# A change to a kernel

A Trainium2 kernel in raw Bass. Each change is traced through the code before it is run; then its result is given, and at the end why.

## The inputs

From the reference program:

~~~python
kernel_name = 'mk_seq_preln_d1_jaxref_r8_61decb'
_drawn_inputs = setup_inputs
def setup_inputs(seed: int=0):
    np.random.seed(seed)
    _w = jnp.asarray
    def _L0_attn_setup():
        import jax, jax.numpy as jnp
        import numpy as np
        import math
        NH, NKV, D = (32, 8, 128)
        def _alibi_slopes(n):
            cp2 = 2 ** math.floor(math.log2(n))
            base = 2.0 ** (-8.0 / cp2)
            slopes = base ** np.arange(1, cp2 + 1, dtype=np.float32)
            if cp2 != n:
                extra_base = 2.0 ** (-4.0 / cp2)
                extra = extra_base ** np.arange(1, 1 + 2 * (n - cp2), 2, dtype=np.float32)
                slopes = np.concatenate([slopes, extra])
            return slopes.astype(np.float32)
        key = jax.random.key(seed)
        k1, k2, k3 = jax.random.split(key, 3)
        B, S, H = (4, 128, 512)
        qkv_out = NH * D + 2 * NKV * D
        return {'hidden_states': jax.random.normal(k1, (B, S, H), jnp.float32) * 0.02, 'w_qkv': jax.random.normal(k2, (H, qkv_out), jnp.float32) * 0.02, 'w_o': jax.random.normal(k3, (NH * D, H), jnp.float32) * 0.02}
    _L0_attn_in = _L0_attn_setup()
    def _L0_ffn_setup():
        import jax, jax.numpy as jnp
        import numpy as np
        IN_F = 512
        OUT_F = 512
        N_CLUSTERS = 64
        THRESHOLD = 0.01
        TEMPERATURE = 0.1
        BATCH, SEQ = (4, 256)
        key = jax.random.key(seed)
        k1, k2, k3, k4, k5 = jax.random.split(key, 5)
        s = 1.0 / np.sqrt(IN_F)
        return {'input': jax.random.normal(k1, (BATCH, SEQ, IN_F), dtype=jnp.float32), 'weight': jax.random.normal(k2, (OUT_F, IN_F), dtype=jnp.float32) * s, 'bias': jax.random.uniform(k3, (OUT_F,), dtype=jnp.float32, minval=-s, maxval=s), 'centroids': jax.random.normal(k4, (N_CLUSTERS, IN_F), dtype=jnp.float32) * s, 'assignments': jax.random.randint(k5, (OUT_F,), 0, N_CLUSTERS, dtype=jnp.int32)}
    _L0_ffn_in = _L0_ffn_setup()
    _d = {'L0_attn_hidden_states': _L0_attn_in['hidden_states'], 'L0_attn_w_qkv': _L0_attn_in['w_qkv'], 'L0_attn_w_o': _L0_attn_in['w_o'], 'L0_ffn_weight': _L0_ffn_in['weight'], 'L0_ffn_bias': _L0_ffn_in['bias'], 'L0_ffn_centroids': _L0_ffn_in['centroids'], 'L0_ffn_assignments': _L0_ffn_in['assignments']}
    _x0 = _d['L0_attn_hidden_states']
    _d['L0_attn_hidden_states'] = jax.random.normal(jax.random.fold_in(jax.random.key(seed), 1), (8, 256, 512), dtype=_x0.dtype)
    del _x0
    return _d
def setup_inputs(seed=0):
    import zlib
    import numpy as np
    out = dict(_drawn_inputs(seed))
    spreads = {}
    factors = {'L0_ffn_bias': 3.354}
    for name, (base, spread) in spreads.items():
        noise = np.random.default_rng([zlib.crc32(name.encode()), seed]).standard_normal(out[name].shape)
        drawn = base * np.exp(spread * noise) if base else spread * noise
        out[name] = jnp.asarray(drawn.astype(out[name].dtype))
    for name, factor in factors.items():
        out[name] = (out[name] * factor).astype(out[name].dtype)
    return out
~~~

## The kernel

This version passes the check below. Parts that the changes do not touch are left out, as marked.

~~~python
from contextlib import ExitStack
import concourse.bass as bass
from concourse import mybir
ALU = mybir.AluOpType
ACT = mybir.ActivationFunctionType
F32 = mybir.dt.float32
F32R = mybir.dt.float32r
BF16 = mybir.dt.bfloat16
I32 = mybir.dt.int32
AX_X = mybir.AxisListType.X
AX_XY = mybir.AxisListType.XY
P = 128
BATCH, SEQ, HID = 8, 256, 512
NH, NKV, D = 32, 8, 128
HPG = NH // NKV
TOK = BATCH * SEQ
TILES = TOK // P
NC = HID // P
UT = 512
QUADS = TOK // UT
TPQ = UT // P
UNITS = NKV * QUADS
QKV_W = (HPG + 2) * D
# ... lines 24 to 27 left out
CLUSTERS = 64
# ... lines 29 to 31 left out
PROJ_OUTS = 6
CHUNKS = 6
PAIRS = 4
# ... lines 35 to 37 left out
BLK = 32
QTILES = 4
def build(nc, x_in, w_qkv, w_o, w_ffn, b_ffn, cents, assign, out):
    ctx = ExitStack()
    with ctx:
        def sem(name):
            return ctx.enter_context(nc.semaphore(name))
        def sb(name, shape, dt, where=ctx):
            return where.enter_context(nc.sbuf_tensor(name, shape, dt))
# ... lines 47 to 65 left out
        raw = sb("raw", [P, 2, QKV_W], F32, att)
        wqkv_hi = sb("wqkv_hi", [P, NC, QKV_W], F32R, att)
        wqkv_lo = sb("wqkv_lo", [P, NC, QKV_W], F32R, att)
        wo_hi = sb("wo_hi", [P, HPG, HID], F32R, att)
        wo_lo = sb("wo_lo", [P, HPG, HID], F32R, att)
        qT_hi = sb("qT_hi", [P, HPG, UT], F32R, att)
        qT_lo = sb("qT_lo", [P, HPG, UT], F32R, att)
# ... lines 73 to 78 left out
        whole = ExitStack()
        ring_whole = sb("ring_whole", [P, RING, 512], F32, whole)
# ... lines 81 to 87 stand in the diff
        bias = sb("bias", [P, HPG, SEQ], F32, att)
        dist = sb("dist", [P, SEQ], F32, att)
# ... lines 90 to 94 left out
        wT_hi, wT_lo = xnT[:, 1, 0], xnT[:, 1, 1]
# ... lines 96 to 100 left out
        w_raw = sb("w_raw", [P, NC, HID], F32, ffn)
        c_raw = sb("c_raw", [P, 2 * NC, CLUSTERS], F32, ffn)
        assigned = sb("assigned", [CLUSTERS, HID], F32, ffn)
        sb("gap", [P, 20 * 256], F32, ffn)
        selected = sb("selected", [P, TILES * HID], F32, ffn)
        cT = sb("cT", [P, NC, 2, CLUSTERS], F32R, ffn)
# ... lines 107 to 114 left out
        ps = ctx.enter_context(nc.psum_tensor("ps", [P, 8, 512], F32))
        PJ = (0, 1)
        TR = (2, 3)
# ... lines 118 to 126 left out
        wc_loaded = sem("wc_loaded")
        bias_loaded = sem("bias_loaded")
        stored = sem("stored")
        pool_step = sem("pool_step")
        pool_marks = sem("pool_marks")
        ident_ready = sem("ident_ready")
        dist_sq = sem("dist_sq")
        raw_split = sem("raw_split")
# ... lines 135 to 140 left out
        qkv_mm = sem("qkv_mm")
# ... lines 142 to 153 left out
        qkv_hi_done = sem("qkv_hi_done")
        pT_hi_done = sem("pT_hi_done")
# ... lines 156 to 162 stand in the diff
        dve_step = sem("dve_step")
        w_last_lo = sem("w_last_lo")
# ... lines 165 to 171 left out
        ln_lo_done = sem("ln_lo_done")
# ... lines 173 to 180 left out
        oT_lo_done = sem("oT_lo_done")
# ... lines 182 to 189 left out
        v_turned = sem("v_turned")
        v_out = sem("v_out")
# ... lines 192 to 198 stand in the diff
        last_step = sem("last_step")
        last_ready = sem("last_ready")
# ... lines 201 to 203 left out
        def first_raw(c):
            at = (QUADS - 1) * TPQ * HID + (c - 2) * QKV_W
            return raw[:, c, :] if c < 2 else acc[:, at:at + QKV_W]
# ... lines 207 to 240 left out
        def out_bank(u, k):
            return (PJ[1], SC[1], PJ[0], SC[0])[k] if isinstance(u, int) and u == UNITS else PJ[k % 2]
        FIRST_SC = (TR[1], SC[0], SC[1], PV[0], PV[1], SC[0])
        def is_first(u):
            return isinstance(u, int) and u == 0
        def is_second(u):
            return isinstance(u, int) and u == 1
# ... lines 248 to 254 stand in the diff
        STORES = ((0, 4), (4, 4), (8, 4), (12, 2), (14, 1))
        def rows(q, j=0, n=TPQ):
            return bass.ds(q * (TPQ * HID) + j * HID, n * HID)
        def ffn_x(p):
            return (x3T_hi, x3T_lo) if p == QUADS - 1 else (x2T_hi, x2T_lo)
        def ln_part(quad, part, j):
            if isinstance(quad, int) and quad == LAST:
                return (x3T_hi, x3T_lo)[part][:, :, j * P:(j + 1) * P]
            if isinstance(quad, int):
                return xnT[:, quad, part, :, j * P:(j + 1) * P]
            flat = xnT[:].rearrange("p q s c t -> p (q s c t)")
            at = quad * (2 * NC * UT) + part * (NC * UT)
# ... lines 267 to 269 left out
        def head_slices(e):
            b, part = e // 3, e % 3
# ... lines 272 to 276 left out
        def chunk_of(c):
            b, part = c // 3, c % 3
# ... lines 279 to 286 left out
        def pv_view(u, k):
# ... lines 288 to 290 left out
            return bank.rearrange("p (i h c) -> p h i c", i=P // BLK, h=HPG)
        def oT_view(u, part, k):
            tile = part[:, k % 3, :]
            if by_tail(u, LAST_CHUNK[k]):
                return tile
            return tile.rearrange("p (h i c) -> p h i c", i=P // BLK, h=HPG)
# ... lines 297 to 299 left out
            return ps[:, LAST_LOGITS, :].rearrange("p (t s c) -> p t s c", t=TPQ, s=2)
        def by_tail(u, c):
# ... lines 302 to 308 stand in the diff
                return vT[:]
            if isinstance(L, int) and L >= 6:
# ... lines 311 to 313 left out
        def _(sp):
            def load_qkv(g, c):
                rows = w_qkv[c * P:(c + 1) * P, :]
                slot, done = first_raw(c), first_loaded[c]
                sp.dma_start(slot[:, 0:HPG * D], rows[:, bass.ds(g * (HPG * D), HPG * D)]).then_inc(done, 16)
                sp.dma_start(slot[:, HPG * D:HPG * D + D], rows[:, bass.ds(g * D + NH * D, D)]).then_inc(done, 16)
                sp.dma_start(slot[:, HPG * D + D:QKV_W], rows[:, bass.ds(g * D + (NH + NKV) * D, D)]).then_inc(done, 16)
            def load_o(g, h):
                rows = w_o[bass.ds(g * (HPG * D) + h * D, D), :]
                sp.dma_start(raw[:, h % 2, 0:HID], rows).then_inc(first_o_loaded[h % 2], 16)
            for t in range(TPQ):
                sp.dma_start(acc[:, t * HID:(t + 1) * HID], x_in[t * P:(t + 1) * P, :]).then_inc(tile_loaded[t], 16)
# ... lines 326 to 332 left out
            for h in range(2):
                sp.wait_ge(raw_split, h + 1)
                load_o(0, h)
            sp.wait_ge(raw_split, NC)
# ... lines 337 to 371 left out
            def last_qkv(g, c):
                sp.wait_ge(raw_split, g * (2 * NC) + c - 1)
                rows = w_qkv[c * P:(c + 1) * P, :]
                kv = rows[:, NH * D:].rearrange("p (a n) -> p a n", a=2)[:, :, bass.ds(g * D, D)]
                sp.dma_start(raw[:, c % 2, 0:HPG * D], rows[:, bass.ds(g * (HPG * D), HPG * D)]).then_inc(last_loaded[c % 2], 16)
                sp.dma_start(raw[:, c % 2, HPG * D:QKV_W].rearrange("p (a n) -> p a n", a=2), kv).then_inc(last_loaded[c % 2], 16)
# ... lines 378 to 408 left out
            for h in range(2, HPG):
                sp.wait_ge(raw_split, NC + h - 1)
# ... lines 411 to 432 left out
            sp.wait_ge(qkv_mm, PROJ_OUTS * (UNITS - QUADS + 1))
            sp.dma_start(w_raw[:], w_ffn.rearrange("(t p) d -> p t d", p=P)).then_inc(wc_loaded, 16)
            sp.dma_start(c_raw[:, 0:NC, :], cents.rearrange("(t p) n -> p t n", p=P)).then_inc(wc_loaded, 16)
            sp.dma_start(assigned[:].bitcast(I32),
                         assign.rearrange("(a n) -> a n", a=1).broadcast_to([CLUSTERS, HID])).then_inc(assign_loaded, 16)
            sp.wait_ge(raw_split, 2 * NC * NKV)
            sp.dma_start(bias_bc[:], b_ffn.rearrange("(a n) -> a n", a=1).broadcast_to([P, HID])).then_inc(bias_loaded, 16)
# ... lines 440 to 442 left out
            last = UNITS - 1
# ... lines 444 to 454 left out
            for t, n in STORES:
                sp.wait_ge(final, t + n)
                sp.dma_start(out[t * P:(t + n) * P, :].rearrange("(t p) d -> p t d", p=P),
                             acc[:, t * HID:(t + n) * HID].rearrange("p (t d) -> p t d", t=n)).then_inc(stored, 16)
            for half in range(2):
                cols = slice(half * (HID // 2), (half + 1) * (HID // 2))
                sp.wait_ge(final, TILES + half)
                sp.dma_start(out[(TILES - 1) * P:, cols], acc[:, (TILES - 1) * HID + cols.start:(TILES - 1) * HID + cols.stop]).then_inc(stored, 16)
            sp.wait_ge(stored, 16 * (len(STORES) + 2))
        @block.gpsimd
        def _(pool):
            pool.sem_inc(pT_lo_done, CHUNKS)
            pool.memset(ident[:], 0.0).then_inc(pool_step, 1)
# ... lines 468 to 470 left out
            pool.iota(dist[:], [[-1, SEQ]], base=P, channel_multiplier=1,
                      allow_small_or_imprecise_dtypes=True).then_inc(pool_step, 1)
            pool.wait_ge(pool_step, 2)
            pool.affine_select(out=ident[:], in_=ident[:], compare_op=ALU.not_equal, fill=1.0, base=0,
                               pattern=[[-1, P]], channel_multiplier=1).then_inc(ident_ready, 1)
# ... lines 476 to 487 stand in the diff
                pool.dma_start(raw[:, c % 2, 0:HPG * D], rows[:, bass.ds(g * (HPG * D), HPG * D)]).then_inc(raw_loaded[c % 2], 16)
                pool.dma_start(raw[:, c % 2, HPG * D:QKV_W].rearrange("p (a n) -> p a n", a=2), kv).then_inc(raw_loaded[c % 2], 16)
            def load_o(g, h):
                pool.dma_start(raw[:, h % 2, 0:HID], w_o[bass.ds(g * (HPG * D) + h * D, D), :]).then_inc(raw_loaded[h % 2], 16)
            def load_after(g, n):
                pool.wait_ge(raw_split, g * (2 * NC) + n + 1)
                if n + 2 < 2 * NC:
                    load_o(g, n + 2 - NC)
                else:
                    load_qkv(g + 1, n + 2 - 2 * NC)
            def split_qkv(g):
                for c in range(NC):
# ... lines 500 to 503 left out
                        pool.wait_ge(raw_loaded[c % 2], g * 64 - 32)
# ... lines 505 to 516 stand in the diff
                                   ALU.subtract).then_inc(pT_lo_done, 1)
            def sum_scores(u, b):
                pool.wait_ge(s_in[b], u * 16 + 16)
                pool.wait_ge(bias_ready, group_count(u))
                by_head = score_tile(b).rearrange("p (i h c) -> p h i c", i=P // BLK, h=HPG)
                pool.tensor_tensor(by_head, by_head, bias[:, :, P:SEQ].rearrange("p h (i c) -> p h i c", c=BLK),
                                   ALU.add).then_inc(scores_summed, 1)
            def pT_lo_first(u):
                pT_lo_part(u, 0)
                sum_scores(u - 1, 1)
                pT_lo_part(u, 1)
                pT_lo_part(u, 2)
            def v_lo_part(u):
                pool.wait_ge(v_hi_done, u + 1)
                pool.tensor_tensor(v_lo[:].rearrange("p t (a e) -> p a t e", a=P // BLK),
                                   vT[:].rearrange("p (a t e) -> p a t e", a=P // BLK, t=TPQ),
                                   v_hi[:].rearrange("p t (a e) -> p a t e", a=P // BLK).bitcast(F32),
                                   ALU.subtract).then_inc(v_lo_done, 1)
            def plain_body(u):
                pT_lo_first(u)
                for c in range(3, CHUNKS):
                    pT_lo_part(u, c)
                v_lo_part(u)
                sum_scores(u, 0)
            def group(g, last):
# ... lines 542 to 544 left out
                pool.sem_inc(pool_marks, 1)
                pool.tensor_scalar(bias[:], bias[:], ALIBI_BASE ** HPG, 1.0, ALU.mult, ALU.mult).then_inc(bias_ready, 1)
                load_after(g, 2)
                load_after(g, 3)
                for c in range(3, CHUNKS):
                    pT_lo_part(u, c)
                v_lo_part(u)
                sum_scores(u, 0)
                pool.wait_ge(wo_mm, g * (4 * QUADS) + 4)
                split_o(g, 0)
# ... lines 555 to 565 stand in the diff
                pT_lo_part(u + 1, 5)
                if not last:
                    load_after(g, 2 * NC - 2)
# ... lines 569 to 574 stand in the diff
                    for c in range(3, CHUNKS):
                        pT_lo_part(u + 3, c)
                    pool.wait_ge(qkv_mm, (g + 1) * (PROJ_OUTS * QUADS))
                    split_qkv(g + 1)
            SETUP = 2 - NC
            pool.wait_ge(ln_ready, TPQ)
            for c in range(NC - 1):
                pool.wait_ge(w_hi_done, c + 1)
                split(first_raw(c), wqkv_hi[:, c, :], wqkv_lo[:, c, :], None)
            pool.wait_ge(raw_split, NC - 1)
            pool.wait_ge(w_last_lo, 1)
            pool.sem_inc(raw_split, 1)
# ... lines 587 to 596 left out
            pool.wait_ge(dist_sq, 3 + HPG)
            pool.sem_inc(bias_ready, 1)
# ... lines 599 to 604 left out
            pool.wait_ge(raw_split, 2 * NC)
            pool.sem_inc(wo_ready, 1)
# ... lines 607 to 617 left out
            pool.wait_ge(qkv_mm, PROJ_OUTS * QUADS)
            split_qkv(1)
            with pool.Fori(1, NKV - 1) as g:
                group(g, False)
            group(NKV - 1, True)
            def with_bias(p, j):
                at = rows(p, j, 1)
                if p < 2:
                    pool.wait_ge(hits_done, p + 1)
                    pool.tensor_scalar(selected[:, at], bias_bc[:], selects(p)[:, j:j + 1], 1.0, ALU.mult,
                                       ALU.mult).then_inc(bias_scaled, 1)
# ... lines 629 to 633 left out
            plain_body(UNITS - 1)
            with_bias(1, 0)
            with_bias(1, 1)
# ... lines 637 to 644 stand in the diff
                    with_bias(p, j)
        @block.scalar
        def _(act):
            act.sem_inc(pT_hi_done, CHUNKS)
            act.sem_inc(oT_hi_done, QTILES)
            act.sem_inc(cl_exp_done, 1)
# ... lines 651 to 653 left out
            def ln_sums(L):
                act.wait_ge(x_loaded[L], 16)
                for j in range(TPQ):
                    ins = act.activation(ring_whole[:, j, :], acc[:, rows(L, j, 1)], ACT.Copy, accum_out=sums[:, j:j + 1])
                ins.then_inc(sums_done, 1)
            def ln_squares(L):
                act.wait_ge(sums_done, 1)
                act.activation(negmean[:], sums[:], ACT.Copy, scale=-1.0 / HID).then_inc(means_done, 1)
                act.wait_ge(means_done, 1)
                for j in range(TPQ):
                    ins = act.activation(ring_whole[:, j, :], acc[:, rows(L, j, 1)], ACT.Square, bias=negmean[:, j:j + 1],
                                         accum_out=squares[:, j:j + 1])
# ... lines 666 to 671 stand in the diff
                act.wait_ge(qkv_mm, u * PROJ_OUTS + i + 1)
                src = ps[:, proj_bank(u, i), :]
                if i == 0:
                    ins = act.activation(kT[:, :, 0, :], src.rearrange("p (t k) -> p t k", t=TPQ), ACT.Copy)
                else:
                    ins = act.activation(qT_hi[:, i - 1, :], src, ACT.Copy, scale=SCALE)
                ins.then_inc(qkv_hi_done, 1)
            def pT_hi_part(u, c):
                act.wait_ge(pv_mm, u * CHUNKS + c - 1)
                if by_tail(u, c):
                    act.wait_ge(tail_pT_mm, c - 2)
                    source = ps[:, TR[c % 2], :]
                else:
                    act.wait_ge(p_in[c], u * 16)
                    source = whole_slot(c)
                act.activation(pT_hi[:, c % 2, :], source, ACT.Copy).then_inc(pT_hi_done, 1)
            def oT_hi_part(u, k):
                act.wait_ge(pv_mm, u * CHUNKS + LAST_CHUNK[k] + 1)
                act.activation(oT_view(u, oT_hi, k), pv_view(u, k), ACT.Copy).then_inc(oT_hi_done, 1)
# ... lines 691 to 696 left out
            def normalise(u, pair):
                act.wait_ge(rinv_done, u * PAIRS + pair + 1)
                b = pair // 2
                last = isinstance(u, int) and u == UNITS - 1 and pair == PAIRS - 1
# ... lines 701 to 707 left out
            def v_hi_part(u):
                act.wait_ge(v_in, u * 16 + (16 + 16 * (P // BLK) if isinstance(u, int) and u == UNITS - 1 else 16))
                act.wait_ge(pv_mm, u * CHUNKS + CHUNKS)
                act.activation(v_hi[:].rearrange("p t (a e) -> p a t e", a=P // BLK),
                               vT[:].rearrange("p (a t e) -> p a t e", a=P // BLK, t=TPQ), ACT.Copy).then_inc(v_hi_done, 1)
            def copy_logits(p):
                act.wait_ge(logitT_mm, p + 1)
                act.activation(logitT[:], ps[:, logit_bank(p), :], ACT.Copy).then_inc(logitT_copied, 1)
# ... lines 716 to 722 left out
            def copy_low():
                act.wait_ge(logit_mm, QUADS)
                act.activation(logitT[:, 0:TPQ * CLUSTERS].rearrange("p (t c) -> p t c", t=TPQ), last_logits()[:, :, 1, :],
                               ACT.Copy).then_inc(low_copied, 1)
# ... lines 727 to 817 left out
            def first_w_hi(c):
                act.wait_ge(first_loaded[c], 48)
                act.activation(wqkv_hi[:, c, :], first_raw(c), ACT.Copy).then_inc(w_hi_done, 1)
# ... lines 821 to 831 left out
            body(0, True, False, 1, 1)
            second_unit(1)
# ... lines 834 to 845 stand in the diff
            exps(u - 1, 3)
            exps(u - 1, 4)
# ... lines 848 to 858 stand in the diff
            oT_hi_part(u, 2)
            ln_root(6)
            oT_hi_part(u, 3)
# ... lines 862 to 873 left out
        def _(dve):
# ... lines 875 to 879 left out
            dve.sem_inc(oT_lo_done, QTILES)
            dve.sem_inc(added, QTILES)
# ... lines 882 to 885 left out
            def ln_var(L):
                if stats_by_act(L):
                    dve.wait_ge(squares_done, 1)
                    dve.tensor_scalar(rs[:, 0, :], squares[:], 1.0 / HID, LN_EPS, ALU.mult, ALU.add).then_inc(var_ready, 1)
                    return
                dve.wait_ge(ln_step, ln_base(L) + 1)
                dve.sem_inc(dve_marks, 1)
# ... lines 893 to 909 left out
            def ln_apply(L, j, quad, u=None):
                if isinstance(u, int) and u == UNITS:
                    dve.wait_ge(tail_pT_mm, 3 if j == 0 else 2)
                elif u is not None and j == 0:
                    dve.wait_ge(p_turned, u * CHUNKS - 3)
                elif u is not None and j < PROB_TILES:
                    dve.wait_ge(p_turned, u * CHUNKS - 1)
                if not (isinstance(L, int) and L == 0):
                    dve.wait_ge(ln_mm, L * TPQ - TPQ + j + 1)
                    if j >= PROB_TILES and not stats_by_act(L) and not (isinstance(L, int) and L >= 6):
                        dve.wait_ge(ln_mm, L * TPQ + 1)
                if stats_by_act(L):
                    dve.tensor_scalar(ln_tile(L, j), acc[:, rows(quad, j, 1)], negmean[:, j:j + 1], rs[:, 5, j:j + 1],
                                      ALU.add, ALU.mult).then_inc(ln_ready, 1)
                else:
                    dve.tensor_scalar(ln_tile(L, j), acc[:, rows(quad, j, 1)], meanvar[:, j, 0:1], rs[:, 5, j:j + 1],
# ... lines 926 to 931 stand in the diff
                dve.wait_ge(qkv_hi_done, u * (PROJ_OUTS - 1) + i + 1)
                src = ps[:, proj_bank(u, i), :]
                if i == 0:
                    ins = dve.tensor_tensor(kT[:, :, 1, :], src.rearrange("p (t k) -> p t k", t=TPQ),
                                            kT[:, :, 0, :].bitcast(F32), ALU.subtract)
                else:
                    ins = dve.scalar_tensor_tensor(qT_lo[:, i - 1, :], src, SCALE, qT_hi[:, i - 1, :].bitcast(F32),
                                                   ALU.mult, ALU.subtract)
                ins.then_inc(qk_lo_done, 1)
            def turn_v(u):
                dve.wait_ge(qkv_mm, u * PROJ_OUTS + PROJ_OUTS)
                dve.wait_ge(v_lo_done, u)
                dve.wait_ge(p_turned, u * CHUNKS)
                dve.transpose(vT[:].rearrange("p (b t e) -> p t b e", b=P // BLK, t=TPQ),
                              ps[:, proj_bank(u, PROJ_OUTS - 1), :].rearrange("p (t b c) -> p t b c", t=TPQ, b=P // BLK)).then_inc(v_turned, 1)
            def turn_scores(u, b):
# ... lines 948 to 953 left out
                dve.transpose(score_tile(b).rearrange("p (j h c) -> p h j c", h=HPG, c=BLK),
                              ps[:, score_bank(u, 3 * b), :].rearrange("p (h r j) -> p h j r", h=HPG, j=P // BLK)).then_inc(keys_turned, 1)
            def turn(v, c):
# ... lines 957 to 964 left out
                if qt == 0:
                    source = score_tile(b).rearrange("p (j h c) -> p h j c", j=P // BLK, h=HPG)
                else:
                    source = prob[:, 1:3, :].rearrange("p t (e k) -> p (t e) k", e=2)[:, :, kt * P:(kt + 1) * P]
                    source = source.rearrange("p h (j c) -> p h j c", c=BLK)
                dve.transpose(whole_slot(c).rearrange("p (j h c) -> p h j c", h=HPG, c=BLK), source).then_inc(p_turned, 1)
            def tail_pT_lo_part(c):
                dve.wait_ge(pT_hi_done, UNITS * CHUNKS + c + 1)
                dve.wait_ge(pv_mm, UNITS * CHUNKS + (1 if c == CHUNKS - 1 else c - CHUNKS + 1))
                dve.tensor_tensor(ring_slot(c), ps[:, TR[c % 2], :], pT_hi[:, c % 2, :].bitcast(F32),
                                  ALU.subtract).then_inc(tail_pT_lo, 1)
            def oT_lo_part(u, k):
                dve.wait_ge(oT_hi_done, u * QTILES + k + 1)
                dve.tensor_tensor(oT_view(u, oT_lo, k), pv_view(u, k), oT_view(u, oT_hi, k).bitcast(F32),
                                  ALU.subtract).then_inc(oT_lo_done, 1)
# ... lines 980 to 983 left out
            def add_bias(u, e):
                b, part = e // 3, e % 3
# ... lines 986 to 991 left out
                dve.wait_ge(s_mm, u * BIASED + 3 * b + part + 2)
                dve.sem_inc(dve_marks, 1)
# ... lines 994 to 1003 left out
            def invert_sums(u, pair):
                dve.wait_ge(exp_done, u * BIASED + (2, 3, 5, 6)[pair])
                at = slice(pair * HPG, (pair + 1) * HPG)
# ... lines 1007 to 1009 left out
            def cluster_bias(p):
# ... lines 1011 to 1014 left out
                dve.tensor_scalar(cl_bias[:], cl_nmax[:], INV_TEMP, None, ALU.mult).then_inc(cl_max_done, 1)
            def cluster_hits(p):
# ... lines 1017 to 1019 left out
                for j in range(TPQ):
# ... lines 1021 to 1026 stand in the diff
                                  cl_exp[:].rearrange("p (t c) -> p c t", c=CLUSTERS), AX_X, ALU.max).then_inc(ffn_step, 1)
                ffn_wait(p, 4)
                dve.sem_inc(hits_done, 1)
            def last_max():
# ... lines 1031 to 1037 left out
                dve.tensor_scalar(cl_bias[:], cl_nmax[:], INV_TEMP, None, ALU.mult).then_inc(cl_max_done, 1)
            def last_cluster_hits():
                dve.wait_ge(cl_exp_done, QUADS + 1)
                dve.tensor_scalar(cl_rinv[:], cl_sum[:], THRESHOLD, None, ALU.mult).then_inc(last_step, 1)
# ... lines 1042 to 1049 left out
                dve.sem_inc(hits_done, 1)
            def dense_part(p, quad, j):
# ... lines 1052 to 1054 left out
                dve.scalar_tensor_tensor(selected[:, at], ps[:, dense_bank(p, j), :], selects(p)[:, j:j + 1], selected[:, at],
                                         ALU.mult, ALU.add).then_inc(dense_out, 1)
            def body(u, proj, attn, L=None, quad=None, source=None, p=None, lag=2):
                for i in range(PROJ_OUTS + lag - 2):
# ... lines 1059 to 1074 left out
                    if proj and i == PROJ_OUTS - 1:
# ... lines 1076 to 1078 left out
                    if attn:
# ... lines 1080 to 1085 left out
                        if i - lag in (1, 2):
                            oT_lo_part(u, i - lag - 1)
                    if L is not None and attn:
                        if i == 1:
                            ln_scale(L)
                            ln_apply(L, 0, source, u)
# ... lines 1092 to 1101 stand in the diff
                            ln_stats_of(L, source, 1)
                        elif i == 1:
                            ln_stats_of(L, source, 2)
                            ln_stats_of(L, source, 3)
                            ln_var(L)
                        elif i == 2:
                            ln_scale(L)
                            ln_apply(L, 0, source)
                        elif i == 3:
                            ln_apply(L, 1, source)
                            ln_apply(L, 2, source)
                        else:
                            if i == 4:
                                ln_apply(L, 3, source)
                            for j in ln_tiles_at(u, i):
                                ln_lo(L, j, quad)
                if is_first(u):
# ... lines 1119 to 1136 left out
                    ln_lo(2, 0, 2)
                    ln_lo(2, 1, 2)
                    turn(u, 2)
# ... lines 1140 to 1149 stand in the diff
                    add_bias(u, 0)
                    add_bias(u, 1)
                    invert_sums(u, 0)
                add_out(u, 1)
                if p is not None:
                    cluster_bias(p)
                    if p == 1:
# ... lines 1157 to 1162 stand in the diff
                    add_bias(u, 1)
                if p == 0:
                    dense_part(p, source, 1)
                if p is not None:
# ... lines 1167 to 1172 left out
                if p == 0:
                    dense_part(p, source, 2)
# ... lines 1175 to 1217 left out
            dve.sem_inc(dense_out, TPQ)
# ... lines 1219 to 1225 left out
            for j in range(TPQ):
                ln_lo(0, j, 0)
            dve.wait_ge(w_hi_done, NC)
            dve.tensor_tensor(wqkv_lo[:, NC - 1, :], first_raw(NC - 1), wqkv_hi[:, NC - 1, :].bitcast(F32),
                              ALU.subtract).then_inc(w_last_lo, 1)
            dve.wait_ge(dist_sqrt, 1)
            step(dve.reciprocal(bias[:, 1, :], bias[:, 0, :]))
            step(dve.tensor_tensor(bias[:, 2, :], bias[:, 1, :], dist[:], ALU.mult))
            step(dve.tensor_tensor(bias[:, 3, :], bias[:, 2, :], bias[:, 0, :], ALU.add))
            dve.tensor_scalar(dist[:], bias[:, 3, :], -0.5, None, ALU.mult).then_inc(dist_ready, 1)
            dve.wait_ge(x_loaded[1], 16)
            body(0, True, False, 1, 1, 1)
            dve.wait_ge(x_loaded[3], 16)
            second_unit(1)
# ... lines 1240 to 1250 stand in the diff
            dve.tensor_scalar(onehot[:], assigned[:], cluster_id[:], None, ALU.is_equal).then_inc(onehot_ready, 1)
            dve.wait_ge(bias_loaded, 16)
            body(UNITS - 2, True, True, 4, 0, 0, 0)
            body(UNITS - 1, True, True, 5, 0, 1, 1)
            u = UNITS
            def finish(t, n):
                at = slice(t * HID, (t + n) * HID)
                mask = ps[:, MASK_BANK, :].bitcast(I32).rearrange("p (a n) -> p a n", a=1).broadcast_to([P, n, HID])
# ... lines 1259 to 1263 left out
            find_max(u - 1, 1)
            dve.wait_ge(added, u * QTILES)
# ... lines 1266 to 1275 stand in the diff
            tail_pT_lo_part(4)
            ln_var(6)
            tail_pT_lo_part(5)
            oT_lo_part(u, 2)
# ... lines 1280 to 1287 left out
            oT_lo_part(u, 3)
            add_and_count(1)
            for j in range(TPQ):
                ln_lo(6, j, 0)
# ... lines 1292 to 1297 left out
            cluster_bias(2)
            for j in range(TPQ):
# ... lines 1300 to 1305 stand in the diff
            dve.wait_ge(sel_mm, 2)
            finish(0, 4)
# ... lines 1308 to 1320 left out
            for half in range(2):
                cols = slice(half * (HID // 2), (half + 1) * (HID // 2))
# ... lines 1323 to 1325 left out
                dve.scalar_tensor_tensor(selected[:, at], ps[:, (PV[1], TR[0])[half], cols], selects(3)[:, 3:4], selected[:, at],
                                         ALU.mult, ALU.add).then_inc(dense_out, 1)
# ... lines 1328 to 1330 left out
        def _(pe):
# ... lines 1332 to 1339 left out
            pe.sem_inc(pv_mm, CHUNKS)
            pe.sem_inc(wo_mm, QTILES)
# ... lines 1342 to 1346 left out
            def ln_transpose(L, j):
                pe.wait_ge(ln_ready, L * TPQ + j + 1)
                if stats_by_act(L):
                    if j == 0:
                        pe.wait_ge(scores_biased, 2)
                    elif j >= 2:
                        pe.wait_ge(ln_lo_done, L * TPQ + j - 1)
                elif not own_banks(L) and j == TPQ - 1:
                    pe.wait_ge(ln_lo_done, L * TPQ + 1)
                for c in range(NC):
                    ins = pe.transpose(ps[:, ln_bank(L, j), c * P:(c + 1) * P], ln_tile(L, j)[:, c * P:(c + 1) * P], ident[:])
                ins.then_inc(ln_mm, 1)
            def project_first():
                pe.wait_ge(ln_hi_done, TPQ)
                x_hi, x_lo = [lambda c, part=part: xnT[:, 0, part, c, :] for part in range(2)]
                cols = (HPG * D, 0)
# ... lines 1363 to 1373 left out
                for i in range(2):
                    for c in range(NC):
                        if i == 0:
# ... lines 1377 to 1393 stand in the diff
                for h in range(HPG):
                    col = (h % 2) * SEQ + kt * P
                    source = prob[:, 1 + h // 2, col:col + P] if qt else prob[:, 0, h * P:(h + 1) * P]
                    ins = pe.transpose(ps[:, TR[c % 2], h * P:(h + 1) * P], source, ident[:])
# ... lines 1398 to 1469 left out
            def dense(p, j, chunks=range(NC)):
                at = slice(j * P, (j + 1) * P)
                n = p * TPQ + j
                if 0 in chunks and n < FFN_TAIL:
                    pe.wait_ge(dense_out, n + 3)
                elif 0 in chunks and p == QUADS - 1 and j < 2:
                    pe.wait_ge(dense_out, n + 1)
                x_hi, x_lo = ffn_x(p)
                for c in chunks:
                    term = ((x_hi[:, c, at], x_lo[:, c, at]), (wT_hi[:, c, :], wT_lo[:, c, :]))
                    ins = three_pass(ps[:, dense_bank(p, j), :], [term], c == 0, c == NC - 1)
                if NC - 1 in chunks:
                    ins.then_inc(dense_mm, 1)
            def body(u, proj, attn, L=None, p=None, lag=2):
                for i in range(PROJ_OUTS + lag - 2):
                    if proj and i < PROJ_OUTS:
                        if i < 2:
                            if attn:
                                pe.wait_ge(added, u * QTILES + i - 1)
                        elif i > 2:
                            pe.wait_ge(qk_lo_done, 4 if is_first(u) and i == PROJ_OUTS - 1 else u * 5 + i - 2)
                        if not is_first(u) or i > 1:
                            project(u, i)
                        elif i == 0:
                            project_first()
                    if attn:
# ... lines 1496 to 1508 stand in the diff
                if attn:
# ... lines 1510 to 1516 left out
                if proj:
                    pe.wait_ge(qk_lo_done, u * 5 + 5)
                    if L is not None and attn:
                        pe.wait_ge(ln_lo_done, L * TPQ + 2)
                    scores_by_key(u, 0)
                if attn:
# ... lines 1523 to 1552 left out
                if attn:
                    pe.wait_ge(added, u * QTILES + 2)
                    project_out(u, 3)
                if p == 0:
                    dense(p, 3)
# ... lines 1558 to 1560 left out
            def second_unit(u):
                project(u, 0)
                ln_transpose(2, 0)
                ln_transpose(2, 1)
                project(u, 1)
                pe.wait_ge(keys_turned, 1)
                project(u, 2)
# ... lines 1568 to 1574 stand in the diff
                pe.wait_ge(keys_turned, 2)
# ... lines 1576 to 1584 stand in the diff
                pe.wait_ge(qk_lo_done, u * 5 + 5)
                project_out(u, 1)
# ... lines 1587 to 1652 left out
            dense(2, 0, (0, 1))
            transpose_logits(2)
            dense(2, 0, (2, 3))
            pe.wait_ge(added, u * QTILES + QTILES)
            for j in range(TPQ):
                ln_transpose(7, j)
            logits_by_token(3)
            dense(2, 1)
            dense(2, 2, (0, 1))
# ... lines 1662 to 1664 left out
                pe.matmul(any_hits, quad_hits[:, p * CLUSTERS:(p + 1) * CLUSTERS], ones[:], start=p == 0, stop=False)
            pe.wait_ge(last_ready, 1)
# ... lines 1667 to 1676 stand in the diff
            dense(3, 1)
            dense(3, 2)
# ... lines 1679 to 1682 left out
def kernel(**inputs):
# ... lines 1684 to 1688 left out
    for name in _INS:
        a = np.ascontiguousarray(inputs[name])
        if name == 'L0_attn_hidden_states':
            a = a.reshape(TOK, HID)
        elif name in ('L0_ffn_weight', 'L0_ffn_centroids'):
# ... lines 1694 to 1700 left out
~~~

## The check

Each version is built for the chip and then run in the instruction-level simulator with its race detector on. The run must end, and the outputs must be finite and agree with the reference within bounds. A version can fail by a data race, a semaphore race, a deadlock, NaN or inf, wrong values, a read of memory that it has not written, or a refusal by the build. The simulator fills memory that was never written with NaN and refuses most reads of bytes that still belong to an earlier tile. The race detector takes semaphore waits and drains, with what follows from them, as order. Queue order serves between TensorE's matmuls and transposes, except in the row-tile case below; on another engine it does not order a compute instruction's write after an earlier compute instruction's read, whatever the distance. It also counts as data races, when nothing orders them, two engines on one PSUM bank and 32-partition quadrant, reads included; two matmuls from different row tiles of one tiling mode into one bank and quadrant; and two Pool instructions in which different Q7 cores both read or both write the same 16 partitions, the cores being counted from each operand's start partition. A wait on an engine's compute instruction covers its earlier compute instructions. Most reads of SBUF or PSUM bytes last written under another tensor's name are refused, padding included.

## Change 1, to the kernel above

~~~diff
--- before.py
+++ after.py
@@ -81,7 +81,7 @@
         whole.close()
         ring = sb("ring", [P, RING, 512], F32R, att)
         early = ExitStack()
-        early_x = sb("early_x", [P, TPQ, HID], F32, early)
+        early_x = sb("early_x", [P, 6, HID], F32, early)
         early.close()
         oT_hi = sb("oT_hi", [P, 3, 512], F32R, att)
         oT_lo = sb("oT_lo", [P, 3, 512], F32R, att)
@@ -156,7 +156,6 @@
         oT_hi_done = sem("oT_hi_done")
         exp_done = sem("exp_done")
         v_hi_done = sem("v_hi_done")
-        wT_hi_done = sem("wT_hi_done")
         logitT_copied = sem("logitT_copied")
         cl_exp_done = sem("cl_exp_done")
         low_copied = sem("low_copied")
@@ -192,7 +191,7 @@
         v_in = sem("v_in")
         v_lo_done = sem("v_lo_done")
         added = sem("added")
-        wT_lo_done = sem("wT_lo_done")
+        wT_done = sem("wT_done")
         cl_max_done = sem("cl_max_done")
         hits_done = sem("hits_done")
         dense_out = sem("dense_out")
@@ -248,7 +247,7 @@
         def ln_tiles_at(u, i):
             if u < 2:
                 return {4: (0, 1), 5: (2, 3)}.get(i, ())
-            return {3: (0,), 4: (1, 2), 5: (3,)}.get(i, ())
+            return {4: (0, 1, 2), 5: (3,)}.get(i, ())
         def score_bank(u, i):
             return FIRST_SC[i] if is_first(u) else SC[i % 2]
         MASK_BANK = PJ[1]
@@ -302,7 +301,7 @@
             return isinstance(u, int) and u == UNITS and c >= 3
         def ln_tile(L, j):
             if stats_by_act(L):
-                return early_x[:, j, :]
+                return early_x[:, j if j < TPQ - 1 else 5, :]
             if j < PROB_TILES:
                 return prob[:, j, :]
             if isinstance(L, int) and L == 0:
@@ -476,12 +475,29 @@
             pool.tensor_scalar(dist[:], dist[:], 1.0, None, ALU.max).then_inc(dist_sq, 1)
             pool.wait_ge(ident_ready, 1)
             pool.tensor_tensor(fold[:], ident[:, 0:CLUSTERS], ident[:, CLUSTERS:P], ALU.add).then_inc(ffn_consts, 1)
+            def split_hi(source, hi):
+                pool.sem_inc(pool_marks, 1)
+                pool.tensor_scalar(hi, source, 1.0, 1.0, ALU.mult, ALU.mult).then_inc(pool_step, 1)
+            def split_lo(source, hi, lo, count):
+                if count is not None:
+                    pool.wait_ge(pool_step, count)
+                else:
+                    pool.sem_inc(pool_marks, 1)
+                pool.tensor_tensor(lo, source, hi.bitcast(F32), ALU.subtract).then_inc(raw_split, 1)
             def split(source, hi, lo, count):
-                pool.sem_inc(pool_marks, 1)
                 if count is not None:
-                    pool.tensor_scalar(hi, source, 1.0, 1.0, ALU.mult, ALU.mult).then_inc(pool_step, 1)
-                    pool.wait_ge(pool_step, count)
-                pool.tensor_tensor(lo, source, hi.bitcast(F32), ALU.subtract).then_inc(raw_split, 1)
+                    split_hi(source, hi)
+                split_lo(source, hi, lo, count)
+            def split_dense(c):
+                pool.wait_ge(wc_loaded, 32)
+                pool.wait_ge(qkv_mm, PROJ_OUTS * (UNITS - 2))
+                if c < NC:
+                    source, hi, lo = w_raw[:, c, :], wT_hi[:, c, :], wT_lo[:, c, :]
+                else:
+                    source, hi, lo = c_raw[:, 0:NC, :], cT[:, :, 0, :], cT[:, :, 1, :]
+                split_hi(source, hi)
+                pool.wait_ge(pool_step, 2 * NC * NKV + SETUP + c + 1)
+                pool.tensor_tensor(lo, source, hi.bitcast(F32), ALU.subtract).then_inc(wT_done, 1)
             def load_qkv(g, c):
                 rows = w_qkv[c * P:(c + 1) * P, :]
                 kv = rows[:, NH * D:].rearrange("p (a n) -> p a n", a=2)[:, :, bass.ds(g * D, D)]
@@ -505,12 +521,17 @@
                     else:
                         pool.wait_ge(last_loaded[c % 2], g * 32)
                     split(raw[:, c % 2, :], wqkv_hi[:, c, :], wqkv_lo[:, c, :], g * (2 * NC) + SETUP + c + 1)
-            def split_o(g, h):
-                if isinstance(g, int) and g == 0:
+            def split_o(g, h, part=None):
+                if part == 1:
+                    pass
+                elif isinstance(g, int) and g == 0:
                     pool.wait_ge(first_o_loaded[h % 2], 16 * (h // 2 + 1))
                 else:
                     pool.wait_ge(raw_loaded[h % 2], g * 64 - 32 + 16 * (h // 2 + 1))
-                split(raw[:, h % 2, 0:HID], wo_hi[:, h, :], wo_lo[:, h, :], g * (2 * NC) + SETUP + NC + h + 1)
+                if part != 1:
+                    split_hi(raw[:, h % 2, 0:HID], wo_hi[:, h, :])
+                if part != 0:
+                    split_lo(raw[:, h % 2, 0:HID], wo_hi[:, h, :], wo_lo[:, h, :], g * (2 * NC) + SETUP + NC + h + 1)
             def pT_lo_part(u, c):
                 pool.wait_ge(pT_hi_done, u * CHUNKS + c + 1)
                 pool.tensor_tensor(ring_slot(c), whole_slot(c), pT_hi[:, c % 2, :].bitcast(F32),
@@ -555,11 +576,14 @@
                 load_after(g, NC)
                 pT_lo_part(u + 1, 0)
                 sum_scores(u, 1)
-                for h in range(1, HPG):
-                    pT_lo_part(u + 1, h)
-                    split_o(g, h)
-                    if h == 1:
-                        load_after(g, NC + 1)
+                pT_lo_part(u + 1, 1)
+                split_o(g, 1)
+                load_after(g, NC + 1)
+                pT_lo_part(u + 1, 2)
+                split_o(g, 2)
+                split_o(g, 3, 0)
+                pT_lo_part(u + 1, 3)
+                split_o(g, 3, 1)
                 pool.wait_ge(raw_split, g * (2 * NC) + 2 * NC)
                 pool.sem_inc(wo_ready, 1)
                 pT_lo_part(u + 1, 4)
@@ -569,6 +593,9 @@
                     load_after(g, 2 * NC - 1)
                 v_lo_part(u + 1)
                 sum_scores(u + 1, 0)
+                if last:
+                    for c in range(NC + 1):
+                        split_dense(c)
                 plain_body(u + 2)
                 if not last:
                     pT_lo_first(u + 3)
@@ -637,8 +664,8 @@
             pT_lo_part(UNITS, 0)
             pT_lo_part(UNITS, 1)
             sum_scores(UNITS - 1, 1)
+            pT_lo_part(UNITS, 2)
             with_bias(1, 2)
-            pT_lo_part(UNITS, 2)
             with_bias(1, 3)
             for p in range(2, QUADS):
                 for j in range(TPQ):
@@ -666,6 +693,8 @@
                 ins.then_inc(squares_done, 1)
             def ln_hi(L, j, quad):
                 act.wait_ge(ln_mm, L * TPQ + j + 1)
+                if isinstance(L, int) and L == QUADS and j == 0:
+                    act.wait_ge(wT_done, NC + 1)
                 act.activation(ln_part(quad, 0, j), ps[:, ln_bank(L, j), :].rearrange("p (c t) -> p c t", c=NC),
                                ACT.Copy).then_inc(ln_hi_done, 1)
             def proj_hi(u, i):
@@ -834,12 +863,6 @@
             body(2, True, True, 3, 3)
             with act.Fori(QUADS - 1, UNITS - 2) as u:
                 body(u, True, True)
-            act.wait_ge(wc_loaded, 32)
-            act.wait_ge(qkv_mm, PROJ_OUTS * (UNITS - 2))
-            for c in range(NC):
-                act.activation(wT_hi[:, c, :], w_raw[:, c, :], ACT.Copy).then_inc(wT_hi_done, 1)
-            act.wait_ge(raw_split, 2 * NC * NKV)
-            act.activation(cT[:, :, 0, :], c_raw[:, 0:NC, :], ACT.Copy).then_inc(wT_hi_done, 1)
             body(UNITS - 2, True, True, 4, 0, 0)
             body(UNITS - 1, True, True, 5, 0, 1)
             u = UNITS
@@ -848,11 +871,11 @@
             pT_hi_part(u, 0)
             pT_hi_part(u, 1)
             normalise(u - 1, 2)
+            pT_hi_part(u, 2)
             exps(u - 1, 5)
-            pT_hi_part(u, 2)
+            pT_hi_part(u, 3)
+            oT_hi_part(u, 0)
             normalise(u - 1, 3)
-            oT_hi_part(u, 0)
-            pT_hi_part(u, 3)
             oT_hi_part(u, 1)
             pT_hi_part(u, 4)
             pT_hi_part(u, 5)
@@ -926,6 +949,8 @@
                                       ALU.subtract, ALU.mult).then_inc(ln_ready, 1)
             def ln_lo(L, j, quad):
                 dve.wait_ge(ln_hi_done, L * TPQ + j + 1)
+                if isinstance(L, int) and L == QUADS and j == 0:
+                    dve.wait_ge(wT_done, NC + 1)
                 dve.tensor_tensor(ln_part(quad, 1, j), ps[:, ln_bank(L, j), :].rearrange("p (c t) -> p c t", c=NC),
                                   ln_part(quad, 0, j).bitcast(F32), ALU.subtract).then_inc(ln_lo_done, 1)
             def proj_lo(u, i):
@@ -1021,6 +1046,7 @@
                     e = cl_exp[:, j * CLUSTERS:(j + 1) * CLUSTERS]
                     ins = dve.tensor_scalar(e, e, cl_rinv[:, j:j + 1], THRESHOLD, ALU.mult, ALU.is_gt)
                 ins.then_inc(ffn_step, 1)
+            def cluster_any(p):
                 ffn_wait(p, 3)
                 dve.tensor_reduce(selects(p), cl_exp[:].rearrange("p (t c) -> p t c", t=TPQ), AX_X, ALU.max)
                 dve.tensor_reduce(quad_hits[:, bass.ds(p * CLUSTERS, CLUSTERS)],
@@ -1092,10 +1118,12 @@
                         elif i == 2:
                             ln_apply(L, 1, source, u)
                             ln_apply(L, 2, source, u)
-                        elif i == 3:
+                        elif i == 4:
                             ln_apply(L, 3, source, u)
-                        for j in ln_tiles_at(u, i - 1):
-                            ln_lo(L, j, quad)
+                            ln_lo(L, 0, quad)
+                        elif i == 5:
+                            ln_lo(L, 1, quad)
+                            ln_lo(L, 2, quad)
                     elif L is not None:
                         if i == 0:
                             ln_stats_of(L, source, 0)
@@ -1140,10 +1168,10 @@
                     ln_apply(2, 3, 2)
                     proj_lo(u + 1, 2)
                     return
+                if L is not None:
+                    ln_lo(L, 3, quad)
                 add_out(u, 0)
                 turn_scores(u, 0)
-                if L is not None:
-                    ln_lo(L, 3, quad)
                 oT_lo_part(u, 2)
                 oT_lo_part(u, 3)
                 if p is None:
@@ -1157,6 +1185,7 @@
                         add_bias(u, 0)
                         add_bias(u, 1)
                     cluster_hits(p)
+                    cluster_any(p)
                 if p == 0:
                     dense_part(p, source, 0)
                     add_bias(u, 0)
@@ -1240,11 +1269,6 @@
             body(2, True, True, 3, 3, 3)
             with dve.Fori(QUADS - 1, UNITS - 2) as u:
                 body(u, True, True)
-            for c in range(NC):
-                dve.wait_ge(wT_hi_done, c + 1)
-                dve.tensor_tensor(wT_lo[:, c, :], w_raw[:, c, :], wT_hi[:, c, :].bitcast(F32), ALU.subtract).then_inc(wT_lo_done, 1)
-            dve.wait_ge(wT_hi_done, NC + 1)
-            dve.tensor_tensor(cT[:, :, 1, :], c_raw[:, 0:NC, :], cT[:, :, 0, :].bitcast(F32), ALU.subtract).then_inc(wT_lo_done, 1)
             dve.wait_ge(ffn_consts, 3)
             dve.wait_ge(assign_loaded, 16)
             step(dve.tensor_copy(assigned[:], assigned[:].bitcast(I32)))
@@ -1266,10 +1290,10 @@
             ln_stats_of(6, 2, 0)
             invert_sums(u - 1, 3)
             ln_stats_of(6, 2, 1)
+            tail_pT_lo_part(3)
+            oT_lo_part(u, 0)
             dense_part(1, 1, 2)
             ln_stats_of(6, 2, 2)
-            oT_lo_part(u, 0)
-            tail_pT_lo_part(3)
             ln_stats_of(6, 2, 3)
             oT_lo_part(u, 1)
             dense_part(1, 1, 3)
@@ -1300,6 +1324,7 @@
                 ln_lo(7, j, LAST)
             cluster_hits(2)
             last_max()
+            cluster_any(2)
             last_cluster_hits()
             dve.wait_ge(sel_mm, 1)
             dve.tensor_scalar(cluster_sel[:], ps[0:CLUSTERS, PV[0], 0:P], 0.0, None, ALU.is_gt).then_inc(csel_ready, 1)
@@ -1377,17 +1402,18 @@
                             pe.wait_ge(*((raw_split, c + 1) if c < NC - 1 else (w_last_lo, 1)))
                         ins = one(i, c, wqkv_lo, x_hi, stop=c == NC - 1)
                     ins.then_inc(qkv_mm, 1)
-            def project(u, i):
+            def project(u, i, chunks=range(NC)):
                 col = HPG * D if i == 0 else (HPG + 1) * D if i == PROJ_OUTS - 1 else (i - 1) * D
                 flat = xnT[:].rearrange("p q s c t -> p (q s c t)")
                 at = [quad_of(u) * (2 * NC * UT) + n * UT for n in range(2 * NC)]
                 terms = [((wqkv_hi[:, c, col:col + D], wqkv_lo[:, c, col:col + D]),
                           (flat[:, bass.ds(at[c], UT)], flat[:, bass.ds(at[NC + c], UT)])) for c in range(NC)]
-                for c in range(NC):
+                for c in chunks:
                     if i == 0:
                         pe.wait_ge(raw_split, (u >> 2) * (2 * NC) + c + 1)
                     ins = three_pass(ps[:, proj_bank(u, i), :], terms[c:c + 1], c == 0, c == NC - 1)
-                ins.then_inc(qkv_mm, 1)
+                if NC - 1 in chunks:
+                    ins.then_inc(qkv_mm, 1)
             def transpose_probs(u, c):
                 b, qt, kt = chunk_of(c)
                 pe.wait_ge(probs_ready, u * PAIRS - PAIRS + pair_of(c) + 1)
@@ -1496,13 +1522,13 @@
                         if i == 1:
                             pe.wait_ge(v_lo_done, u)
                         if i == 1 and p is not None:
-                            pe.wait_ge(wT_lo_done, NC + 1)
+                            pe.wait_ge(wT_done, NC + 1)
                             pe.wait_ge(cl_exp_done, p + 1)
                             pe.wait_ge(dense_out, p * TPQ + TPQ)
                         if lag <= i < CHUNKS - 2 + lag:
                             apply_v(u, i - lag)
                     if L is not None:
-                        if attn and i == 3:
+                        if attn and i == 4:
                             pe.wait_ge(scores_biased, u * BIASED - 1)
                         for j in ln_tiles_at(u, i):
                             ln_transpose(L, j)
@@ -1568,7 +1594,6 @@
                 pe.wait_ge(qk_lo_done, u * 5 + 1)
                 project(u, 3)
                 ln_transpose(2, 2)
-                ln_transpose(2, 3)
                 pe.wait_ge(qk_lo_done, u * 5 + 2)
                 project(u, 4)
                 pe.wait_ge(v_lo_done, u)
@@ -1576,9 +1601,11 @@
                 pe.wait_ge(scores_biased, 4)
                 apply_v(u, 0)
                 pe.wait_ge(qk_lo_done, u * 5 + 3)
-                project(u, 5)
+                project(u, 5, (0, 1, 2))
                 apply_v(u, 1)
+                project(u, 5, (3,))
                 apply_v(u, 2)
+                ln_transpose(2, 3)
                 pe.wait_ge(qk_lo_done, u * 5 + 4)
                 pe.wait_ge(wo_ready, 1)
                 project_out(u, 0)
@@ -1667,10 +1694,11 @@
             for j in range(TPQ):
                 ins = pe.matmul(any_hits, last_hits[:, j * CLUSTERS:(j + 1) * CLUSTERS], ones[:], start=False, stop=j == TPQ - 1)
             ins.then_inc(sel_mm, 1)
+            dense(2, 2, (2,))
             pe.wait_ge(csel_ready, 1)
             pe.wait_ge(onehot_ready, 1)
             pe.matmul(ps[:, MASK_BANK, :], cluster_sel[:], onehot[:], start=True, stop=True).then_inc(sel_mm, 1)
-            dense(2, 2, (2, 3))
+            dense(2, 2, (3,))
             pe.wait_ge(cl_exp_done, QUADS)
             dense(2, 3)
             dense(3, 0)
~~~

### Trace

1. The hunks, in the diff's order:
 - `early_x` goes from 4 to 6 tiles of [P, 512] F32, and L=2 tile 3 moves to index 5.
 - `wT_hi_done` and `wT_lo_done` merge into `wT_done`.
 - `ln_tiles_at` now gives (0,1,2) at i=4 and (3,) at i=5.
 - Pool `split` becomes `split_hi`/`split_lo`, `split_dense` is new, and `split_o` gains a part.
 - `group` interleaves `split_o(g, 3, 0)` and runs five `split_dense` calls when `last`.
 - In the Pool tail, `pT_lo_part(UNITS, 2)` goes before `with_bias(1, 2)`.
 - `ln_hi` and `ln_lo` wait for `wT_done` 5 at L=4, j=0, and the ACT and DVE weight splits go.
 - The ACT and DVE tails are reordered, and `cluster_hits` loses its second half to `cluster_any`.
 - The DVE LN steps in `body` shift.
 - PE `project` takes chunks; in `second_unit`, `ln_transpose(2, 3)` moves after `apply_v(u, 2)`; the last `dense(2, 2)` is split differently.

2. Space for `early_x`. It takes 6·512·4 = 12288 bytes. Its region is then reused by `oT_hi` and `oT_lo`, each 3·512·4 = 6144 bytes, together 12288. The early tensor ends exactly at the end of `oT_lo`, so the peak does not grow. Tiles 0..2 lie on `oT_hi` slots 0..2, and tile 5 on `oT_lo` slot 2.

3. Can `oT_lo_part(1, k)` overwrite tile 5 before the transpose reads it? Slots are k % 3, so k=0 hits slot 0, k=1 slot 1 and k=2 slot 2. The k=2 write follows `oT_hi_done`, whose ACT producer waits for `pv_mm` at `LAST_CHUNK[2]`. That table is unprinted; with three chunks per batch (c // 3) and two query tiles, k=2 ends on a chunk of the second batch, after `apply_v(u, 2)`. The transpose is issued before `apply_v(u, 3)`, and the Trainium skill states that matmuls complete in program order. The old place (slot 0) would have been overwritten by k=0, so the new index matches the new position.

4. Can the later `ln_transpose(2, 3)` deadlock? Ahead of it PE waits for `qk_lo_done` 8, `v_lo_done` 1, `scores_biased` 4 and chunks 0..2. The count 8 comes from `proj_lo(u + 1, 2)`, printed at the end of DVE's `body(0)`, and `ln_apply(2, 3, 2)` is just before it. `project_out(u, 0)` waits for 9, but only after the transpose. Whether ACT's and DVE's `second_unit` place the tile-3 `ln_hi`/`ln_lo` before the add that raises `scores_biased` to 4 is not printed, so this remains open.

5. Pool counts. Setup leaves `pool_step` at 2, since group 0's first `split_o` waits for 0 − 2 + 4 + 0 + 1 = 3. Group 0 ends at 6, and group 1, c=0 waits for 8 − 2 + 1 = 7. After group 7 the value is 64 − 2 = 62. `split_dense(c)` waits for 64 − 2 + c + 1 = 63..67, each after its own `split_hi`. Counts agree. `split_o(g, 3, 1)` keeps its count because `pT_lo_part` does not raise `pool_step`.

6. Does the early `split_hi` of `wo_hi[:, 3]` overwrite weights in use? `pool.wait_ge(wo_mm, g * (4 * QUADS) + 4)` precedes all four parts. With the initial 4, that means every output product of earlier groups. The raw slot is reloaded only on `raw_split`, which follows `split_lo`.

7. `split_dense` operands. Its target is xnT quad 1 for `c < NC`, and `cT` in the last call. It waits for `qkv_mm` 6·30 = 180, so units 0..29 have been projected, as the removed ACT code required. `wc_loaded` 32 covers both DMAs. The removed ACT wait on `raw_split` 64 is replaced by Pool's own `pool.wait_ge(raw_split, g * (2 * NC) + 2 * NC)` = 64 at g=7, earlier in the same group. Shapes are [P,512] and [P,4,64]; all operands are in SBUF, legal for Pool.

8. Consumers of the weights. PE waits for `wT_done` 5 before its p=0 work. Five increments come, c=0..4. ACT and DVE meet the same wait at L=4, j=0. Pool waits there on nothing from body 30, and body 30's `pT_lo_part` is reached only afterwards. Formerly ACT waited for the same loads before body 30, so Pool's first chunk of unit 30 was already behind them. No cycle appears.

9. DVE lost its indirect order before writing `assigned` and `onehot`. `turn_v(29)` already waited for `qkv_mm` 180, and `assign_loaded` covers the DMA. The address of `onehot` is unprinted. If it lies over raw, order comes through `wo_ready`, PE's output products and DVE's `add_out`; the `wo_ready` wait is printed only for `second_unit`.

10. LN schedule for L=3..5. DVE: tile 0 applied at i=1, tiles 1 and 2 at i=2, tile 3 with `ln_lo` 0 at i=4, `ln_lo` 1 and 2 at i=5, then 3. PE transposes 0, 1, 2 at i=4, and those need `ln_ready` only up to tile 2. DVE's `ln_apply(L, 3)` waits for `ln_mm` L·4+1, met at PE's i=4. PE tile 3 at i=5 needs `ln_lo` 0, issued at DVE's i=4. The chain advances on the printed lines; ACT's loop is unprinted. `scores_biased` moved to i=4 with the first tile, so the bank guard still precedes the first write.

11. Tail. `pT_hi_part(u, 3)` waits for `pv_mm` 6u+2, chunk 1 done, and `tail_pT_mm` 1, now before `normalise(u - 1, 3)`. Chunk 3 is the first chunk of the second batch and should need only pair 2. DVE's `tail_pT_lo_part(3)` follows `invert_sums(u - 1, 3)`, so it does not hold that back. PE's order there is unprinted; a transpose of chunk 5 before `apply_v(u, 1)` would stall it. Pool's `sum_scores(UNITS - 1, 1)` still comes before chunk 2.

12. `cluster_any(2)` now reads `cl_exp` after `last_max()` has raised `cl_max_done`. Can ACT's last exponentials overwrite `cl_exp` first? Only if they target that tensor without another wait. Those ACT lines and the destination are left out. DVE's `cl_rinv` rewrite comes later, and `hits_done` keeps its order. This is the riskiest read.

13. PE pieces. `project(u, 5, (0, 1, 2))` then `(3,)` keeps start at c=0 and stop at c=3, incrementing `qkv_mm` once. The interposed `apply_v` writes PV, not the projection's bank. `dense(2, 2, (2,))` and `(3,)` increment `dense_mm` once.

14. Weighing: no printed line yields a certain fault. Open points are the `cl_exp` overwrite (a race), and the `second_unit` and tail orders (deadlock). The riskiest new access with a printed closure is the Pool write into xnT quad 1, closed by `pool.wait_ge(qkv_mm, PROJ_OUTS * (UNITS - 2))`. The forecast is a pass, with moderate doubt.

Verdict before the run: it passes the check (chance of passing: 66 in 100).

### Result

The version passed the check. It also gave the right result on a Trainium2 chip.

## Why change 1 passed

A near version failed with a data race:

~~~text
RaceCondition: Single-core race (core 0)
READ(early_x) without proper synchronization with prior op WRITE(oT_lo) which is DVE instruction #98, but this READ is only synchronized with DVE instructions through #93.
Prior Instruction I-2249 : DVE TensorTensor wait:S[oT_hi_done]>=5 out=[dt.float32r@oT_lo_set:[[1536, 128], [1, 512]]] in=[dt.float32@ps_set+2048:[[4096, 128], [32, 4], [128, 4], [1, 32]], dt.float32@oT_hi_set:[[1536, 128], [1, 512]]] op=AluOpType.subtract  update:S[oT_lo_done]++1
[cut]
~~~

From that version to this one:

~~~diff
--- before.py
+++ after.py
@@ -82,5 +82,5 @@
         ring = sb("ring", [P, RING, 512], F32R, att)
         early = ExitStack()
-        early_x = sb("early_x", [P, TPQ, HID], F32, early)
+        early_x = sb("early_x", [P, 6, HID], F32, early)
         early.close()
         oT_hi = sb("oT_hi", [P, 3, 512], F32R, att)
@@ -302,5 +302,5 @@
         def ln_tile(L, j):
             if stats_by_act(L):
-                return early_x[:, j, :]
+                return early_x[:, j if j < TPQ - 1 else 5, :]
             if j < PROB_TILES:
                 return prob[:, j, :]
~~~

The easiest place to break is the fourth L=2 tile in `early_x`, since `ln_transpose(2, 3)` now follows `apply_v(u, 2)` in `second_unit`. `early_x` shares bytes with `oT_hi` and `oT_lo`.

With the near version's `return early_x[:, j, :]`, tile 3 starts at 3·2048 = 6144 bytes, which is `oT_lo` slot 0. `oT_lo_part(1, 0)` writes that slot after waiting for `oT_hi_done` 1·4 + 0 + 1 = 5. The message prints that very wait on I-2249, with slot 0 as output. Its ACT producer waits for `pv_mm` at `LAST_CHUNK[0]` (not printed), and the message reports that nothing orders the write and the read of `early_x`. The message cuts the reading instruction, but slot 0 of `oT_lo` overlaps only tile 3 of `early_x`, and the transpose that this change moved, `ln_transpose(2, 3)`, reads that tile.

`return early_x[:, j if j < TPQ - 1 else 5, :]` puts the tile on `oT_lo` slot 2, first rewritten by `oT_lo_part(1, 2)`. That waits for `oT_hi_done` 7, whose producer waits for `pv_mm` at `LAST_CHUNK[2]` (not printed; likely in the second batch). Such a chunk is issued after the transpose, and the Trainium skill's TensorE page says matmuls complete in program order. The deciding rule, reuse only after the reader, comes from the race message. In the starting kernel, the transpose stood before `apply_v(u, 0)`.

The trace in hindsight. Step 3 decided it: "The old place (slot 0) would have been overwritten by k=0" is exactly the near version's race, and it closed the new place with slot 2 and PE order. That rested on the unprinted `LAST_CHUNK`, an inference the pass supports.

The recounts hold: 12288 bytes, `pool_step` 62 then 63 to 67, `qkv_mm` 180, `raw_split` 64, `pv_mm` 6u+2.

The pass settles, in the checker, the doubts of steps 4, 9, 11 and 12, which rested on left-out ACT, DVE, PE or address lines. Step 14 named the `xnT` write the riskiest new access with a printed closure and did not list the `early_x` tile among its open points, though step 3 had closed it on the unprinted `LAST_CHUNK`; the near run shows that tile as a real hazard.

To carry over. When a compute instruction's read of a temporarily aliased buffer is moved later, map the tile to the slot it shares and check that the first write of that slot waits, directly or through other engines' waits, on the reading instruction or on a compute instruction or an explicit drain that the same engine issued after it.
